# A change to a kernel

A Trainium2 kernel in raw Bass. Each change is traced through the code before it is run; then its result is given, and at the end why.

## The inputs

From the reference program:

~~~python
kernel_name = 'mk_conv_seq_d2_conv_nchw128_r2_a7c1d2'
~~~

The reference program's inputs, by name, type and shape:

~~~text
x: float32 [4, 64, 32, 32]
L0_conv_norm_w: float32 [64]
L0_conv_norm_b: float32 [64]
L0_conv_Wq: float32 [64, 64]
L0_conv_bq: float32 [64]
L0_conv_Wk: float32 [64, 64]
L0_conv_bk: float32 [64]
L0_conv_Wv: float32 [64, 64]
L0_conv_bv: float32 [64]
L0_conv_Wo: float32 [64, 64]
L0_conv_bo: float32 [64]
L1_conv_gamma: float32 [64]
L1_conv_beta: float32 [64]
L1_conv_wq: float32 [64, 64]
L1_conv_bq: float32 [64]
L1_conv_wk: float32 [64, 64]
L1_conv_bk: float32 [64]
L1_conv_wv: float32 [64, 64]
L1_conv_bv: float32 [64]
L1_conv_wo: float32 [64, 64]
L1_conv_bo: float32 [64]
~~~

## The kernel

This version passes the check below.

~~~python
from contextlib import ExitStack
import concourse.bass as bass
from concourse import mybir
ALU = mybir.AluOpType
ACT = mybir.ActivationFunctionType
AX = mybir.AxisListType
F32 = mybir.dt.float32
F32R = mybir.dt.float32r
P = 128
C = P // 2
WA = WB = 0
WQ, WK = WA, WA + C
NORM_W, NORM_B, BIAS_QK = P, P + 1, P + 2
VAL_T = P + 3
OUT_W = VAL_T + P
BIAS_O, BIAS_V = OUT_W + P, OUT_W + P + 1
LAYER_COLS = OUT_W + P + 2
EPS = (1e-5, 1e-6)
LAYERS = 2
RING = 3
CHUNKS = 4
QUARTER = P // 4
NEIGHBOUR = [lane ^ 1 for lane in range(32)]
def attention_pair(nc, x, layer_params, consts, out):
    B, _, HALF = x.shape
    N = 2 * HALF
    TILES = N // P
    UNITS = LAYERS * B
    LAST = UNITS - 1
    SCALE = float(C) ** -0.5
    JS = HALF // P
    POOL_ADDS = TILES - 2
    with ExitStack() as ctx:
        def sb(name, shape, dt=F32):
            return ctx.enter_context(nc.sbuf_tensor(name, shape, dt))
        def psum(name, shape):
            return ctx.enter_context(nc.psum_tensor(name, shape, F32))
        def sem(name):
            return ctx.enter_context(nc.semaphore(name))
        xs = sb("xs", [P, (LAYERS + 1) * B * HALF])
        layer = [sb(f"layer{n}", [P, LAYER_COLS]) for n in range(LAYERS)]
        wvo = [sb(f"wvo{n}", [P, P]) for n in range(LAYERS)]
        out_const = [sb(f"out_const{n}", [P, 1]) for n in range(LAYERS)]
        bias_q = [sb(f"bias_q{n}", [P, 1]) for n in range(LAYERS)]
        bias_k = [sb(f"bias_k{n}", [P, 1]) for n in range(LAYERS)]
        const_sb = sb("const_sb", [P, 2 * P])
        ident = const_sb[:, 0:P]
        ones = sb("ones", [P, C])
        ones_r = sb("ones_r", [P, P], F32R)
        minus_half = sb("minus_half", [P, 1])
        warm = sb("warm", [P, 1])
        stats = sb("stats", [P, 24])
        moments = sb("moments", [P, 2])
        neg_mean = sb("neg_mean", [P, 1])
        var_eps = sb("var_eps", [P, 1])
        rstd = sb("rstd", [P, 1])
        gain = sb("gain", [P, UNITS])
        shift = sb("shift", [P, UNITS])
        h = sb("h", [P, HALF])
        q_hi = [sb(f"q_hi{b}", [P, HALF], F32R) for b in range(RING)]
        q_lo = [sb(f"q_lo{b}", [P, HALF], F32R) for b in range(RING)]
        keys = [sb(f"keys{b}", [P, 2 * N], F32R) for b in range(RING)]
        full_q = sb("full_q", [P, HALF])
        full_k = sb("full_k", [P, HALF])
        q_row = [sb(f"q_row{b}", [P, HALF], F32R) for b in range(2)]
        vals = [sb(f"vals{b}", [P, HALF]) for b in range(RING)]
        part_max = [sb(f"part_max{b}", [P, 2 * TILES]) for b in range(2)]
        neg_max = sb("neg_max", [P, TILES])
        max_cols = sb("max_cols", [P, TILES * C])
        max_rows = sb("max_rows", [TILES, P], F32R)
        probs = [sb(f"probs{t}", [P, N]) for t in range(TILES)]
        prob_sum = [sb(f"prob_sum{b}", [P, N]) for b in range(2)]
        attn = [sb(f"attn{b}", [P, HALF]) for b in range(2)]
        den = sb("den", [P, HALF // 2])
        quarter_rden = sb("quarter_rden", [P, HALF // 2])
        rden = sb("rden", [P, HALF])
        ps_scores = [psum(f"ps_scores{b}", [P, N]) for b in range(2)]
        ps_max = psum("ps_max", [P, N])
        ps_attn = psum("ps_attn", [P, HALF])
        ps_misc = psum("ps_misc", [P, HALF])
        x_in = [sem(f"x_in{b}") for b in range(B)]
        params_in = [sem(f"params_in{n}") for n in range(LAYERS)]
        consts_in = sem("consts_in")
        ones_set = sem("ones_set")
        half_set = sem("half_set")
        ones_r_set = sem("ones_r_set")
        wvo_zero = sem("wvo_zero")
        rows_zero = sem("rows_zero")
        cols_zero = sem("cols_zero")
        biases_set = sem("biases_set")
        setup_mm = sem("setup_mm")
        setup_done = sem("setup_done")
        stat_step = sem("stat_step")
        var_ready = sem("var_ready")
        rstd_ready = sem("rstd_ready")
        gain_ready = sem("gain_ready")
        affine_ready = sem("affine_ready")
        h_ready = sem("h_ready")
        proj_mm = sem("proj_mm")
        q_hi_done = sem("q_hi_done")
        k_hi_done = sem("k_hi_done")
        q_full = sem("q_full")
        k_full = sem("k_full")
        q_lo_done = sem("q_lo_done")
        k_lo_done = sem("k_lo_done")
        first_k_hi = sem("first_k_hi")
        first_q_lo = sem("first_q_lo")
        first_k_lo = sem("first_k_lo")
        v_mm = sem("v_mm")
        v_copied = sem("v_copied")
        x_biased = sem("x_biased")
        hi_swapped = [sem(f"hi_swapped{b}") for b in range(RING)]
        lo_swapped = [sem(f"lo_swapped{b}") for b in range(RING)]
        max_mm = sem("max_mm")
        max_done = sem("max_done")
        max_joined = sem("max_joined")
        max_turned = sem("max_turned")
        max_staged = sem("max_staged")
        row_in = [sem(f"row_in{b}") for b in range(2)]
        scores_mm = sem("scores_mm")
        exp_done = sem("exp_done")
        pv_mm = sem("pv_mm")
        first_added = sem("first_added")
        added = sem("added")
        late_added = sem("late_added")
        den_mm = sem("den_mm")
        den_copied = sem("den_copied")
        attn_copied = sem("attn_copied")
        quarter_done = sem("quarter_done")
        rden_in = sem("rden_in")
        rden_done = sem("rden_done")
        normed = sem("normed")
        final_done = sem("final_done")
        stored = sem("stored")
        def slot(unit):
            return slice(unit * HALF, (unit + 1) * HALF)
        def chunk(c):
            return slice(c * HALF // CHUNKS, (c + 1) * HALF // CHUNKS)
        def halves():
            return (slice(0, HALF), slice(HALF, N))
        def ring_count(unit):
            return 32 * (unit // RING + 1)
        def last_row(unit):
            return 32 * (unit // 2) if unit % 2 == 0 else 32 * (unit // 2 + 1)
        HI, LO = slice(0, HALF), slice(HALF, N)
        HI_X, LO_X = slice(N, N + HALF), slice(N + HALF, 2 * N)
        LATE = prob_sum[(LAST + 1) % 2]
        EARLY = 4
        block = ctx.enter_context(nc.Block())
        @block.sync
        def _(sp):
            for b in range(B):
                sp.dma_start(xs[:, slot(b)], x[b]).then_inc(x_in[b], 16)
            def swap_hi(u):
                t = keys[u % RING]
                sp.wait_ge(k_hi_done if u else first_k_hi, u if u else 1)
                sp.dma_start(t[0:C, HI_X].bitcast(F32), t[C:P, HI].bitcast(F32)).then_inc(hi_swapped[u % RING], 16)
                sp.dma_start(t[C:P, HI_X].bitcast(F32), t[0:C, HI].bitcast(F32)).then_inc(hi_swapped[u % RING], 16)
            def swap_lo(u):
                t = keys[u % RING]
                sp.wait_ge(k_lo_done if u else first_k_lo, u if u else 1)
                sp.dma_start(t[0:C, LO_X].bitcast(F32), t[C:P, LO].bitcast(F32)).then_inc(lo_swapped[u % RING], 16)
                sp.dma_start(t[C:P, LO_X].bitcast(F32), t[0:C, LO].bitcast(F32)).then_inc(lo_swapped[u % RING], 16)
            def place_rows(u):
                sp.wait_ge(max_staged, u + 1)
                if u == 1:
                    sp.wait_ge(rows_zero, 1)
                for n in range(2):
                    row = q_row[u % 2][n * C:n * C + 1, :].bitcast(F32).rearrange("p (t n) -> p t n", t=JS)
                    sp.dma_start(row, max_rows[n * JS:(n + 1) * JS, :].bitcast(F32)).then_inc(row_in[u % 2], 16)
            def spread_rden(u):
                sp.wait_ge(quarter_done, 2 * u + 2)
                if u:
                    sp.wait_ge(normed, u)
                for block in range(4):
                    rows = slice(block * QUARTER, (block + 1) * QUARTER)
                    for c in range(2):
                        at = (block // 2 * 2 + c) * QUARTER
                        sp.dma_start(rden[rows, c * HALF // 2:(c + 1) * HALF // 2],
                                     quarter_rden[at:at + QUARTER, :]).then_inc(rden_in, 16)
            def store(image, parts):
                unit = UNITS - B + image
                for part in range(parts):
                    sp.wait_ge(final_done, unit + 1 + part)
                    cols = slice(part * HALF // parts, (part + 1) * HALF // parts)
                    at = (unit + B) * HALF
                    sp.dma_start(out[image, :, cols], xs[:, at + cols.start:at + cols.stop]).then_inc(stored, 16)
            for u in range(2):
                swap_hi(u)
                swap_lo(u)
            for w in range(UNITS):
                if w:
                    spread_rden(w - 1)
                if w + 2 < UNITS:
                    swap_hi(w + 2)
                    swap_lo(w + 2)
                if w + 1 < UNITS:
                    place_rows(w + 1)
                if w > B:
                    store(w - 1 - B, 1)
            store(B - 1, CHUNKS)
            sp.wait_ge(stored, 16 * (B - 1 + CHUNKS))
        @block.gpsimd
        def _(pool):
            pool.memset(ones[:, :], 1.0).then_inc(ones_set, 1)
            pool.memset(minus_half[:, :], -0.5).then_inc(half_set, 1)
            for n in range(LAYERS):
                pool.memset(wvo[n][:, :], 0.0).then_inc(wvo_zero, 1)
            pool.memset(max_cols[:, :], 0.0).then_inc(cols_zero, 1)
            pool.memset(ones_r[:, :].bitcast(F32), 1.0).then_inc(ones_r_set, 1)
            def root(u):
                pool.wait_ge(var_ready, u + 1)
                if u:
                    pool.wait_ge(gain_ready, u)
                pool.tensor_tensor(rstd[:, :], var_eps[:, :], minus_half[:, :], ALU.pow).then_inc(rstd_ready, 1)
            def low_parts_first():
                pool.wait_ge(q_hi_done, 1)
                pool.wait_ge(q_full, 1)
                pool.tensor_tensor(q_lo[0][:, :], full_q[:, :], q_hi[0][:, :].bitcast(F32),
                                   ALU.subtract).then_inc(first_q_lo, 1)
                pool.wait_ge(first_k_hi, 1)
                pool.wait_ge(k_full, 1)
                pool.tensor_tensor(keys[0][:, LO], full_k[:, :], keys[0][:, HI].bitcast(F32),
                                   ALU.subtract).then_inc(first_k_lo, 1)
            def add(u, t):
                pool.wait_ge(exp_done, TILES * u + t + 1)
                if t == 2:
                    pool.wait_ge(first_added, u + 1)
                else:
                    pool.wait_ge(added, POOL_ADDS * u + t - 2)
                total = prob_sum[u % 2]
                pool.tensor_tensor(total[:, :], total[:, :], probs[t][:, :], ALU.add).then_inc(added, 1)
            def finish(u):
                a = attn[u % 2]
                pool.wait_ge(rden_in, 128 * (u + 1))
                pool.wait_ge(attn_copied, u + 1)
                pool.tensor_tensor(a[:, :], a[:, :], rden[:, :], ALU.mult).then_inc(normed, 1)
                pool.wait_ge(normed, u + 1)
                pool.wait_ge(x_biased, u + 1)
                pool.tensor_tensor(xs[:, slot(u + B)], a[:, :], xs[:, slot(u)], ALU.add).then_inc(final_done, 1)
            def finish_last(u):
                a = attn[u % 2]
                at = (u + B) * HALF
                pool.wait_ge(attn_copied, u + 1)
                for c in range(CHUNKS):
                    cols = chunk(c)
                    pool.wait_ge(rden_done, c + 1)
                    pool.tensor_tensor(a[:, cols], a[:, cols], rden[:, cols], ALU.mult).then_inc(normed, 1)
                    pool.wait_ge(normed, u + c + 1)
                    pool.tensor_tensor(xs[:, at + cols.start:at + cols.stop], a[:, cols],
                                       xs[:, u * HALF + cols.start:u * HALF + cols.stop],
                                       ALU.add).then_inc(final_done, 1)
            pool.wait_ge(half_set, 1)
            root(0)
            pool.memset(q_row[1][:, :].bitcast(F32), 0.0).then_inc(rows_zero, 1)
            root(1)
            low_parts_first()
            for u in range(2, B):
                root(u)
            for w in range(UNITS):
                for t in range(2, TILES if w < LAST else EARLY):
                    add(w, t)
                    if t == 3 and w:
                        finish(w - 1)
                    if t == 5 and B <= w + 3 < UNITS:
                        root(w + 3)
            pool.wait_ge(x_biased, UNITS)
            finish_last(LAST)
        @block.scalar
        def _(act):
            act.wait_ge(half_set, 1)
            act.activation(warm[:, :], minus_half[:, :], ACT.Exp)
            act.dma_start(layer[0][:, :], layer_params[0]).then_inc(params_in[0], 16)
            act.dma_start(const_sb[:, :], consts).then_inc(consts_in, 16)
            act.dma_start(layer[1][:, :], layer_params[1]).then_inc(params_in[1], 16)
            def spread_biases(n):
                act.wait_ge(params_in[n], 16)
                for rows in (slice(0, C), slice(C, P)):
                    act.activation(bias_q[n][rows, :], layer[n][0:C, BIAS_QK:BIAS_QK + 1], ACT.Copy)
                    mm = act.activation(bias_k[n][rows, :], layer[n][C:P, BIAS_QK:BIAS_QK + 1], ACT.Copy)
                mm.then_inc(biases_set, 1)
            def apply_norm(u):
                act.wait_ge(affine_ready, u + 1)
                if u:
                    act.wait_ge(v_mm, u)
                act.activation(h[:, :], xs[:, slot(u)], ACT.Identity, bias=shift[:, u:u + 1],
                               scale=gain[:, u:u + 1]).then_inc(h_ready, 1)
            def high_q(u):
                act.wait_ge(biases_set, u // B + 1)
                act.wait_ge(proj_mm, u + 1)
                act.activation(q_hi[u % RING][:, :], ps_scores[0][:, HI], ACT.Identity,
                               bias=bias_q[u // B][:, :]).then_inc(q_hi_done, 1)
            def high_k(u):
                act.activation(keys[u % RING][:, HI], ps_scores[0][:, LO], ACT.Identity,
                               bias=bias_k[u // B][:, :]).then_inc(k_hi_done, 1)
            def whole_q(u):
                act.activation(full_q[:, :], ps_scores[0][:, HI], ACT.Identity,
                               bias=bias_q[u // B][:, :]).then_inc(q_full, 1)
            def whole_k(u):
                act.wait_ge(first_k_hi, 1)
                act.activation(full_k[:, :], ps_scores[0][:, LO], ACT.Identity,
                               bias=bias_k[u // B][:, :]).then_inc(k_full, 1)
            def copy_v(u):
                act.wait_ge(v_mm, u + 1)
                act.activation(vals[u % RING][:, :], ps_misc[:, :], ACT.Copy).then_inc(v_copied, 1)
            def bias_x(u):
                act.wait_ge(setup_done, u // B + 1)
                act.wait_ge(h_ready, u + 1)
                act.activation(xs[:, slot(u)], xs[:, slot(u)], ACT.Identity,
                               bias=out_const[u // B][:, :]).then_inc(x_biased, 1)
            def stage_first(u):
                act.wait_ge(max_turned, u + 1)
                act.activation(q_row[u % 2][:, :], ps_misc[:, :], ACT.Copy).then_inc(max_staged, 1)
            def stage_max(u):
                if u > 1:
                    act.wait_ge(row_in[(u - 1) % 2], last_row(u - 1))
                act.wait_ge(max_turned, u + 1)
                act.activation(max_rows[:, :], ps_misc[0:TILES, 0:P], ACT.Copy).then_inc(max_staged, 1)
            def exp(u, t):
                act.wait_ge(scores_mm, TILES * u + t + 1)
                if u:
                    act.wait_ge(pv_mm, TILES * (u - 1) + t + 1)
                    if t < 2:
                        act.wait_ge(first_added, u)
                    else:
                        act.wait_ge(added, POOL_ADDS * (u - 1) + t - 1)
                act.activation(probs[t][:, :], ps_scores[t % 2][:, :], ACT.Exp, scale=SCALE).then_inc(exp_done, 1)
            def copy_den(u):
                act.wait_ge(den_mm, u + 1)
                if u:
                    act.wait_ge(quarter_done, 2 * u)
                act.activation(den[:, :], ps_misc[:, 0:HALF // 2], ACT.Copy).then_inc(den_copied, 1)
            def copy_attn(u):
                act.wait_ge(pv_mm, TILES * (u + 1))
                if u >= 2:
                    act.wait_ge(final_done, u - 1)
                act.activation(attn[u % 2][:, :], ps_attn[:, :], ACT.Copy).then_inc(attn_copied, 1)
            spread_biases(0)
            apply_norm(0)
            high_q(0)
            whole_q(0)
            whole_k(0)
            copy_v(0)
            apply_norm(1)
            bias_x(0)
            spread_biases(1)
            high_q(1)
            high_k(1)
            copy_v(1)
            bias_x(1)
            stage_first(0)
            for w in range(UNITS):
                prep = w + 2 < UNITS
                exp(w, 0)
                exp(w, 1)
                if prep:
                    apply_norm(w + 2)
                if w:
                    copy_attn(w - 1)
                    copy_den(w - 1)
                exp(w, 2)
                exp(w, 3)
                if prep:
                    high_q(w + 2)
                    high_k(w + 2)
                    bias_x(w + 2)
                    copy_v(w + 2)
                exp(w, 4)
                exp(w, 5)
                if w + 1 < UNITS:
                    stage_max(w + 1)
                exp(w, 6)
                exp(w, 7)
            copy_attn(LAST)
        @block.vector
        def _(dve):
            STEPS = 6
            def own_stats(u):
                if u >= B:
                    dve.wait_ge(final_done, u - B + 1)
                else:
                    dve.wait_ge(x_in[u], 16)
                dve.bn_stats(stats[:, 0:6], xs[:, slot(u)]).then_inc(stat_step, 1)
            def group_stats(u):
                base = STEPS * u
                dve.wait_ge(stat_step, base + 1)
                dve.stream_shuffle(stats[:, 6:12], stats[:, 0:6], NEIGHBOUR).then_inc(stat_step, 1)
                dve.wait_ge(stat_step, base + 2)
                dve.tensor_copy(stats[0:C, 12:24], stats[C:P, 0:12]).then_inc(stat_step, 1)
                dve.tensor_copy(stats[C:P, 12:24], stats[0:C, 0:12]).then_inc(stat_step, 1)
                dve.wait_ge(stat_step, base + 4)
                dve.bn_aggr(moments[:, :], stats[:, :]).then_inc(stat_step, 1)
                dve.wait_ge(stat_step, base + 5)
                if u:
                    dve.wait_ge(rstd_ready, u)
                dve.tensor_scalar(var_eps[:, :], moments[:, 1:2], EPS[u // B], None, ALU.add).then_inc(var_ready, 1)
                dve.tensor_scalar(neg_mean[:, :], moments[:, 0:1], -1.0, None, ALU.mult).then_inc(stat_step, 1)
            def affine(u):
                base = STEPS * u
                p = layer[u // B]
                dve.wait_ge(params_in[u // B], 16)
                dve.wait_ge(rstd_ready, u + 1)
                dve.tensor_scalar(gain[:, u:u + 1], rstd[:, :], p[:, NORM_W:NORM_W + 1], None,
                                  ALU.mult).then_inc(gain_ready, 1)
                dve.wait_ge(gain_ready, u + 1)
                dve.wait_ge(stat_step, base + 6)
                dve.tensor_scalar(shift[:, u:u + 1], neg_mean[:, :], gain[:, u:u + 1], p[:, NORM_B:NORM_B + 1],
                                  ALU.mult, ALU.add).then_inc(affine_ready, 1)
            def high_k_first(u):
                dve.wait_ge(biases_set, 1)
                dve.wait_ge(proj_mm, u + 1)
                dve.tensor_scalar(keys[u % RING][:, HI], ps_scores[0][:, LO], bias_k[u // B][:, :], None,
                                  ALU.add).then_inc(first_k_hi, 1)
            def low_q(u):
                dve.wait_ge(q_hi_done, u + 1)
                dve.scalar_tensor_tensor(out=q_lo[u % RING][:, :], in0=ps_scores[0][:, HI],
                                         scalar=bias_q[u // B][:, :], in1=q_hi[u % RING][:, :].bitcast(F32),
                                         op0=ALU.add, op1=ALU.subtract).then_inc(q_lo_done, 1)
            def low_k(u):
                dve.wait_ge(k_hi_done, u)
                dve.scalar_tensor_tensor(out=keys[u % RING][:, LO], in0=ps_scores[0][:, LO],
                                         scalar=bias_k[u // B][:, :], in1=keys[u % RING][:, HI].bitcast(F32),
                                         op0=ALU.add, op1=ALU.subtract).then_inc(k_lo_done, 1)
            def part(u, m, ps=ps_max):
                crossed, j = divmod(m, JS)
                at = 2 * j + crossed
                dve.wait_ge(max_mm, TILES * u + m + 1)
                dve.tensor_reduce(part_max[u % 2][:, at:at + 2 * JS + 1:2 * JS],
                                  ps[:, :].rearrange("p (g n) -> p g n", g=2), AX.X, ALU.max,
                                  negate=True).then_inc(max_done, 1)
            def join(u, joined):
                dve.wait_ge(max_done, TILES * (u + 1))
                if u > 1:
                    dve.wait_ge(max_turned, u)
                dve.tensor_reduce(joined, part_max[u % 2][:, :].rearrange("p (t s) -> p t s", s=2),
                                  AX.X, ALU.min).then_inc(max_joined, 1)
            def first_add(u):
                dve.wait_ge(exp_done, TILES * u + 2)
                if u >= 2:
                    dve.wait_ge(den_mm, u - 1)
                dve.tensor_tensor(prob_sum[u % 2][:, :], probs[0][:, :], probs[1][:, :],
                                  ALU.add).then_inc(first_added, 1)
            def reciprocal(u, c):
                cols = slice(c * P, (c + 1) * P)
                if c == 0:
                    dve.wait_ge(den_copied, u + 1)
                    if u:
                        dve.wait_ge(rden_in, 128 * u)
                dve.reciprocal(quarter_rden[:, cols], den[:, cols]).then_inc(quarter_done, 1)
            def setup(n):
                dve.wait_ge(setup_mm, n + 1)
                dve.wait_ge(params_in[n], 16)
                dve.wait_ge(wvo_zero, n + 1)
                for half in range(2):
                    rows = slice(half * C, half * C + C)
                    dve.tensor_copy(wvo[n][rows, half * C:half * C + C], ps_attn[rows, 0:C])
                dve.tensor_scalar(out_const[n][:, :], ps_attn[:, C:C + 1],
                                  layer[n][:, BIAS_O:BIAS_O + 1], None, ALU.add).then_inc(setup_done, 1)
            def add_late(t):
                dve.wait_ge(exp_done, TILES * LAST + t + 1)
                if t == EARLY + 1:
                    dve.wait_ge(den_mm, LAST)
                    first = probs[EARLY]
                else:
                    dve.wait_ge(late_added, t - EARLY - 1)
                    first = LATE
                dve.tensor_tensor(LATE[:, :], first[:, :], probs[t][:, :], ALU.add).then_inc(late_added, 1)
            own_stats(0)
            group_stats(0)
            affine(0)
            setup(0)
            own_stats(1)
            group_stats(1)
            high_k_first(0)
            affine(1)
            part(0, 0, ps_max)
            part(0, 1, ps_scores[1])
            part(0, 2, ps_max)
            part(0, 3, ps_scores[1])
            part(0, 4, ps_max)
            part(0, 5, ps_scores[1])
            part(0, 6, ps_max)
            part(0, 7, ps_scores[1])
            dve.wait_ge(cols_zero, 1)
            join(0, max_cols[:, ::C])
            low_q(1)
            low_k(1)
            part(1, 0, ps_max)
            setup(1)
            part(1, 1, ps_scores[1])
            for u in range(2, B):
                own_stats(u)
                group_stats(u)
                affine(u)
            for w in range(UNITS):
                prep = w + 2 < UNITS
                nxt = w + 1 < UNITS
                if nxt:
                    part(w + 1, 2)
                if B <= w + 2 < UNITS:
                    affine(w + 2)
                if nxt:
                    part(w + 1, 3)
                first_add(w)
                if nxt:
                    part(w + 1, 4)
                if w:
                    reciprocal(w - 1, 0)
                if nxt:
                    part(w + 1, 5)
                if w:
                    reciprocal(w - 1, 1)
                if prep:
                    low_q(w + 2)
                    low_k(w + 2)
                if nxt:
                    part(w + 1, 6)
                    part(w + 1, 7)
                    join(w + 1, neg_max[:, :])
                if B <= w + 3 < UNITS:
                    own_stats(w + 3)
                if prep:
                    part(w + 2, 0)
                if B <= w + 3 < UNITS:
                    group_stats(w + 3)
                if prep:
                    part(w + 2, 1)
                if w == LAST:
                    for t in range(EARLY + 1, TILES - 1):
                        add_late(t)
            dve.wait_ge(normed, LAST)
            dve.wait_ge(den_mm, UNITS)
            for c in range(CHUNKS):
                dve.reciprocal(rden[:, chunk(c)], ps_misc[:, chunk(c)]).then_inc(rden_done, 1)
        @block.tensor
        def _(pe):
            def keep_warm(times, ps=ps_scores[1]):
                for _ in range(times):
                    pe.matmul(ps[0:C, 0:C], ones[:, :], ones[:, :], start=True, stop=True)
            def project(u):
                p = layer[u // B]
                pe.wait_ge(h_ready, u + 1)
                first, second = slice(0, C), slice(C, P)
                q, k = ps_scores[0][:, HI], ps_scores[0][:, LO]
                pe.matmul(q[first, :], p[first, WQ:WQ + C], h[first, :], start=True, stop=True)
                pe.matmul(q[second, :], p[second, WQ:WQ + C], h[second, :], start=True, stop=True)
                pe.matmul(k[second, :], p[first, WK:WK + C], h[first, :], start=True, stop=True)
                pe.matmul(k[first, :], p[second, WK:WK + C], h[second, :], start=True, stop=True).then_inc(proj_mm, 1)
            def project_v(u):
                for j in range(JS):
                    cols = slice(j * P, (j + 1) * P)
                    mm = pe.matmul(ps_misc[:, cols], h[:, cols], wvo[u // B][:, :], start=True, stop=True)
                mm.then_inc(v_mm, 1)
            def partial_max(u, m, ps=ps_max):
                crossed, j = divmod(m, JS)
                q, k = q_hi[u % RING], keys[u % RING]
                if m == 0:
                    pe.wait_ge(q_hi_done, u + 1)
                    pe.wait_ge(k_hi_done if u else first_k_hi, u if u else 1)
                if m == JS:
                    pe.wait_ge(hi_swapped[u % RING], ring_count(u))
                tile, side = slice(j * P, (j + 1) * P), HI_X if crossed else HI
                pe.matmul(ps[:, HI], q[0:C, tile], k[0:C, side], start=True, stop=True)
                pe.matmul(ps[:, LO], q[C:P, tile], k[C:P, side], start=True, stop=True).then_inc(max_mm, 1)
            def turn_first(u):
                pe.wait_ge(max_joined, u + 1)
                for j in range(JS):
                    cols = slice(j * P, (j + 1) * P)
                    for n in range(2):
                        at = (n * JS + j) * C
                        mm = pe.matmul(ps_misc[n * C:(n + 1) * C, cols], max_cols[:, at:at + C], ident,
                                       start=True, stop=True)
                mm.then_inc(max_turned, 1)
            def turn_max(u):
                pe.wait_ge(max_joined, u + 1)
                pe.transpose(ps_misc[0:TILES, 0:P], neg_max[:, :], ident).then_inc(max_turned, 1)
            def scores(u, t):
                q, ql, k, row = q_hi[u % RING], q_lo[u % RING], keys[u % RING], q_row[u % 2]
                if t == 0:
                    pe.wait_ge(lo_swapped[u % RING], ring_count(u))
                    pe.wait_ge(q_lo_done if u else first_q_lo, u if u else 1)
                g = TILES * u + t
                if g >= 2:
                    pe.wait_ge(exp_done, g - 1)
                ps = ps_scores[t % 2]
                n, j = divmod(t, JS)
                a, b = (1 - n) * N + j * P, n * N + j * P
                top, low = slice(0, C), slice(C, P)
                left, right = ps[:, HI], ps[:, LO]
                pe.matmul(left, k[top, a:a + P], q[top, :], start=True, stop=False)
                pe.matmul(right, k[low, b:b + P], q[low, :], start=True, stop=False)
                pe.matmul(left, k[top, a:a + P], ql[top, :], start=False, stop=False)
                pe.matmul(right, k[low, b:b + P], ql[low, :], start=False, stop=False)
                pe.matmul(left, k[top, a + HALF:a + HALF + P], q[top, :], start=False, stop=False)
                pe.matmul(right, k[low, b + HALF:b + HALF + P], q[low, :], start=False, stop=False)
                if t == 0:
                    if u:
                        pe.wait_ge(row_in[u % 2], last_row(u))
                    else:
                        pe.wait_ge(max_staged, 1)
                pe.matmul(left, ones_r[top, :], row[top, :], start=False, stop=True)
                pe.matmul(right, ones_r[low, :], row[low, :], start=False, stop=True).then_inc(scores_mm, 1)
            def values(u, t):
                if t == 0:
                    pe.wait_ge(v_copied, u + 1)
                    if u:
                        pe.wait_ge(attn_copied, u)
                pe.wait_ge(exp_done, TILES * u + t + 1)
                n, j = divmod(t, JS)
                v = vals[u % RING][:, j * P + n * C:j * P + n * C + C]
                for half, cols in enumerate(halves()):
                    mm = pe.matmul(ps_attn[half * C:(half + 1) * C, :], v, probs[t][:, cols],
                                   start=(t == 0), stop=(t == TILES - 1))
                mm.then_inc(pv_mm, 1)
            def denominators(u):
                pe.wait_ge(added, POOL_ADDS * (u + 1))
                for q in range(4):
                    mm = pe.matmul(ps_misc[q * QUARTER:(q + 1) * QUARTER, 0:HALF // 2], ones[:, 0:QUARTER],
                                   prob_sum[u % 2][:, q * HALF // 2:(q + 1) * HALF // 2], start=True, stop=True)
                mm.then_inc(den_mm, 1)
            def denominators_last(part):
                if part == 0:
                    pe.wait_ge(den_copied, LAST)
                    pe.wait_ge(added, POOL_ADDS * LAST + EARLY - 2)
                elif part == 1:
                    pe.wait_ge(late_added, TILES - EARLY - 2)
                else:
                    pe.wait_ge(exp_done, TILES * UNITS)
                summed = (prob_sum[LAST % 2], LATE, probs[TILES - 1])[part]
                for half, cols in enumerate(halves()):
                    mm = pe.matmul(ps_misc[half * C:(half + 1) * C, :], ones[:, :], summed[:, cols],
                                   start=(part == 0), stop=(part == 2))
                if part == 2:
                    mm.then_inc(den_mm, 1)
            def setup(n):
                p = layer[n]
                pe.wait_ge(params_in[n], 16)
                pe.matmul(ps_attn[:, 0:C], p[0:C, VAL_T:VAL_T + P], p[0:C, OUT_W:OUT_W + C], start=True, stop=True)
                pe.matmul(ps_attn[:, C:C + 1], p[0:C, OUT_W:OUT_W + P], p[0:C, BIAS_V:BIAS_V + 1],
                          start=True, stop=True).then_inc(setup_mm, 1)
            pe.wait_ge(ones_set, 1)
            keep_warm(20)
            setup(0)
            keep_warm(16)
            project(0)
            pe.wait_ge(setup_done, 1)
            project_v(0)
            partial_max(0, 0, ps_max)
            partial_max(0, 1, ps_scores[1])
            for m in range(2, 5):
                pe.wait_ge(max_done, m - 1)
                partial_max(0, m, (ps_max, ps_scores[1])[m % 2])
            pe.wait_ge(q_full, 1)
            pe.wait_ge(k_full, 1)
            project(1)
            pe.wait_ge(v_copied, 1)
            project_v(1)
            setup(1)
            for m in range(5, TILES):
                pe.wait_ge(max_done, m - 1)
                partial_max(0, m, (ps_max, ps_scores[1])[m % 2])
            pe.wait_ge(consts_in, 16)
            pe.wait_ge(v_copied, 2)
            pe.wait_ge(max_done, TILES - 1)
            partial_max(1, 0, ps_max)
            turn_first(0)
            pe.wait_ge(max_done, TILES)
            partial_max(1, 1, ps_scores[1])
            pe.wait_ge(ones_r_set, 1)
            pe.wait_ge(q_lo_done, 1)
            pe.wait_ge(k_lo_done, 1)
            for w in range(UNITS):
                prep = w + 2 < UNITS
                nxt = w + 1 < UNITS
                def next_max(m):
                    if m < TILES and nxt:
                        pe.wait_ge(max_done, TILES * (w + 1) + m)
                        partial_max(w + 1, m)
                    elif m >= TILES and prep:
                        pe.wait_ge(max_done, TILES * (w + 2) + m - TILES)
                        partial_max(w + 2, m - TILES)
                next_max(2)
                scores(w, 0)
                scores(w, 1)
                next_max(3)
                if w:
                    values(w - 1, 6)
                    values(w - 1, 7)
                    pe.wait_ge(max_staged, w + 1)
                    denominators(w - 1)
                next_max(4)
                scores(w, 2)
                scores(w, 3)
                next_max(5)
                if prep:
                    pe.wait_ge(exp_done, TILES * w + 3)
                    project(w + 2)
                values(w, 0)
                values(w, 1)
                if prep:
                    if w:
                        pe.wait_ge(den_copied, w)
                    project_v(w + 2)
                next_max(6)
                if prep:
                    pe.wait_ge(q_lo_done, w + 2)
                    pe.wait_ge(k_lo_done, w + 2)
                scores(w, 4)
                scores(w, 5)
                next_max(7)
                values(w, 2)
                values(w, 3)
                next_max(8)
                if nxt:
                    if prep:
                        pe.wait_ge(v_copied, w + 3)
                    elif w:
                        pe.wait_ge(den_copied, w)
                    turn_max(w + 1)
                scores(w, 6)
                scores(w, 7)
                next_max(9)
                values(w, 4)
                values(w, 5)
            denominators_last(0)
            values(LAST, 6)
            denominators_last(1)
            denominators_last(2)
            values(LAST, 7)
def pack_layer(np, wq, wk, bq, bk, v_rows, o_cols, bv, bo, norm_w, norm_b):
    C = wq.shape[0]
    p = np.zeros((P, LAYER_COLS), wq.dtype)
    for half, at in enumerate((WA, WB)):
        rows = slice(half * C, half * C + C)
        p[rows, at:at + C] = wq
        p[rows, at + C:at + P] = wk
        p[rows, NORM_W] = norm_w
        p[rows, NORM_B] = norm_b
        p[rows, BIAS_QK] = (bq, bk)[half]
        p[rows, BIAS_O] = bo
        p[0:C, VAL_T + half * C:VAL_T + half * C + C] = v_rows
        p[0:C, OUT_W + half * C:OUT_W + half * C + C] = o_cols
    p[0:C, BIAS_V] = bv
    return p
def kernel(**inputs):
    import numpy as np
    import concourse.bacc as bacc
    from concourse.bass_utils import run_bass_kernel_spmd
    a = {k: np.asarray(v) for k, v in inputs.items()}
    x = a["x"]
    B, C, H, W = x.shape
    half = H * W // 2
    xh = np.ascontiguousarray(x.reshape(B, C, 2, half).transpose(0, 2, 1, 3).reshape(B, 2 * C, half))
    g0 = lambda n: a["L0_conv_" + n]
    g1 = lambda n: a["L1_conv_" + n]
    layers = np.stack([
        pack_layer(np, g0("Wq"), g0("Wk"), g0("bq"), g0("bk"), g0("Wv").T, g0("Wo"), g0("bv"), g0("bo"),
                   g0("norm_w"), g0("norm_b")),
        pack_layer(np, g1("wq").T, g1("wk").T, g1("bq"), g1("bk"), g1("wv"), g1("wo").T, g1("bv"), g1("bo"),
                   g1("gamma"), g1("beta")),
    ])
    per_group = C // 32
    group = np.arange(P) % C // per_group
    consts = np.concatenate([np.eye(P), (group[:, None] == group[None, :]) / (4 * per_group)], 1).astype(np.float32)
    nc = bacc.Bacc("TRN2", target_bir_lowering=False, num_devices=1)
    arrays = {"x_dram": xh, "layers_dram": layers, "consts_dram": consts}
    aps = [nc.dram_tensor(k, v.shape, F32, kind="ExternalInput").ap() for k, v in arrays.items()]
    out = nc.dram_tensor("out_dram", xh.shape, F32, kind="ExternalOutput").ap()
    attention_pair(nc, *aps, out)
    r = run_bass_kernel_spmd(nc, [arrays], core_ids=[0])
    got = r.results[0]["out_dram"]
    return got.reshape(B, 2, C, half).transpose(0, 2, 1, 3).reshape(B, C, H, W)
~~~

## The check

Each version is built for the chip and then run in the instruction-level simulator with its race detector on. The run must end, and the outputs must be finite and agree with the reference within bounds. A version can fail by a data race, a semaphore race, a deadlock, NaN or inf, wrong values, a read of memory that it has not written, or a refusal by the build. The simulator fills memory that was never written with NaN and refuses most reads of bytes that still belong to an earlier tile.

## Change 1, to the kernel above

~~~diff
--- before.py
+++ after.py
@@ -71,7 +71,6 @@
         probs = [sb(f"probs{t}", [P, N]) for t in range(TILES)]
         prob_sum = [sb(f"prob_sum{b}", [P, N]) for b in range(2)]
         attn = [sb(f"attn{b}", [P, HALF]) for b in range(2)]
-        den = sb("den", [P, HALF // 2])
         quarter_rden = sb("quarter_rden", [P, HALF // 2])
         rden = sb("rden", [P, HALF])
         ps_scores = [psum(f"ps_scores{b}", [P, N]) for b in range(2)]
@@ -124,7 +123,6 @@
         added = sem("added")
         late_added = sem("late_added")
         den_mm = sem("den_mm")
-        den_copied = sem("den_copied")
         attn_copied = sem("attn_copied")
         quarter_done = sem("quarter_done")
         rden_in = sem("rden_in")
@@ -142,6 +140,8 @@
             return 32 * (unit // RING + 1)
         def last_row(unit):
             return 32 * (unit // 2) if unit % 2 == 0 else 32 * (unit // 2 + 1)
+        def quarter(q):
+            return slice(q * QUARTER, (q + 1) * QUARTER)
         HI, LO = slice(0, HALF), slice(HALF, N)
         HI_X, LO_X = slice(N, N + HALF), slice(N + HALF, 2 * N)
         LATE = prob_sum[(LAST + 1) % 2]
@@ -172,12 +172,10 @@
                 sp.wait_ge(quarter_done, 2 * u + 2)
                 if u:
                     sp.wait_ge(normed, u)
-                for block in range(4):
-                    rows = slice(block * QUARTER, (block + 1) * QUARTER)
-                    for c in range(2):
-                        at = (block // 2 * 2 + c) * QUARTER
-                        sp.dma_start(rden[rows, c * HALF // 2:(c + 1) * HALF // 2],
-                                     quarter_rden[at:at + QUARTER, :]).then_inc(rden_in, 16)
+                for q in (0, 2):
+                    for block in (q, q + 1):
+                        sp.dma_start(rden[quarter(block), 0:HALF // 2],
+                                     quarter_rden[quarter(q), :]).then_inc(rden_in, 16)
             def store(image, parts):
                 unit = UNITS - B + image
                 for part in range(parts):
@@ -260,9 +258,9 @@
             for w in range(UNITS):
                 for t in range(2, TILES if w < LAST else EARLY):
                     add(w, t)
-                    if t == 3 and w:
+                    if t == 4 and w:
                         finish(w - 1)
-                    if t == 5 and B <= w + 3 < UNITS:
+                    if t == 6 and B <= w + 3 < UNITS:
                         root(w + 3)
             pool.wait_ge(x_biased, UNITS)
             finish_last(LAST)
@@ -325,16 +323,19 @@
                     else:
                         act.wait_ge(added, POOL_ADDS * (u - 1) + t - 1)
                 act.activation(probs[t][:, :], ps_scores[t % 2][:, :], ACT.Exp, scale=SCALE).then_inc(exp_done, 1)
-            def copy_den(u):
-                act.wait_ge(den_mm, u + 1)
-                if u:
-                    act.wait_ge(quarter_done, 2 * u)
-                act.activation(den[:, :], ps_misc[:, 0:HALF // 2], ACT.Copy).then_inc(den_copied, 1)
             def copy_attn(u):
                 act.wait_ge(pv_mm, TILES * (u + 1))
                 if u >= 2:
                     act.wait_ge(final_done, u - 1)
                 act.activation(attn[u % 2][:, :], ps_attn[:, :], ACT.Copy).then_inc(attn_copied, 1)
+            def spread_rden(u):
+                act.wait_ge(quarter_done, 2 * u + 2)
+                if u:
+                    act.wait_ge(normed, u)
+                for q in (1, 3):
+                    for block in (q - 1, q):
+                        act.dma_start(rden[quarter(block), HALF // 2:HALF],
+                                      quarter_rden[quarter(q), :]).then_inc(rden_in, 16)
             spread_biases(0)
             apply_norm(0)
             high_q(0)
@@ -357,13 +358,15 @@
                     apply_norm(w + 2)
                 if w:
                     copy_attn(w - 1)
-                    copy_den(w - 1)
                 exp(w, 2)
                 exp(w, 3)
                 if prep:
                     high_q(w + 2)
                     high_k(w + 2)
                     bias_x(w + 2)
+                if w:
+                    spread_rden(w - 1)
+                if prep:
                     copy_v(w + 2)
                 exp(w, 4)
                 exp(w, 5)
@@ -443,10 +446,10 @@
             def reciprocal(u, c):
                 cols = slice(c * P, (c + 1) * P)
                 if c == 0:
-                    dve.wait_ge(den_copied, u + 1)
+                    dve.wait_ge(den_mm, u + 1)
                     if u:
                         dve.wait_ge(rden_in, 128 * u)
-                dve.reciprocal(quarter_rden[:, cols], den[:, cols]).then_inc(quarter_done, 1)
+                dve.reciprocal(quarter_rden[:, cols], ps_misc[:, cols]).then_inc(quarter_done, 1)
             def setup(n):
                 dve.wait_ge(setup_mm, n + 1)
                 dve.wait_ge(params_in[n], 16)
@@ -504,11 +507,9 @@
                 first_add(w)
                 if nxt:
                     part(w + 1, 4)
+                    part(w + 1, 5)
                 if w:
                     reciprocal(w - 1, 0)
-                if nxt:
-                    part(w + 1, 5)
-                if w:
                     reciprocal(w - 1, 1)
                 if prep:
                     low_q(w + 2)
@@ -517,14 +518,14 @@
                     part(w + 1, 6)
                     part(w + 1, 7)
                     join(w + 1, neg_max[:, :])
+                if prep:
+                    part(w + 2, 0)
                 if B <= w + 3 < UNITS:
                     own_stats(w + 3)
                 if prep:
-                    part(w + 2, 0)
+                    part(w + 2, 1)
                 if B <= w + 3 < UNITS:
                     group_stats(w + 3)
-                if prep:
-                    part(w + 2, 1)
                 if w == LAST:
                     for t in range(EARLY + 1, TILES - 1):
                         add_late(t)
@@ -620,7 +621,7 @@
                 mm.then_inc(den_mm, 1)
             def denominators_last(part):
                 if part == 0:
-                    pe.wait_ge(den_copied, LAST)
+                    pe.wait_ge(quarter_done, 2 * LAST)
                     pe.wait_ge(added, POOL_ADDS * LAST + EARLY - 2)
                 elif part == 1:
                     pe.wait_ge(late_added, TILES - EARLY - 2)
@@ -686,12 +687,13 @@
                 if w:
                     values(w - 1, 6)
                     values(w - 1, 7)
-                    pe.wait_ge(max_staged, w + 1)
-                    denominators(w - 1)
                 next_max(4)
                 scores(w, 2)
                 scores(w, 3)
                 next_max(5)
+                if w:
+                    pe.wait_ge(max_staged, w + 1)
+                    denominators(w - 1)
                 if prep:
                     pe.wait_ge(exp_done, TILES * w + 3)
                     project(w + 2)
@@ -699,7 +701,7 @@
                 values(w, 1)
                 if prep:
                     if w:
-                        pe.wait_ge(den_copied, w)
+                        pe.wait_ge(quarter_done, 2 * w)
                     project_v(w + 2)
                 next_max(6)
                 if prep:
@@ -714,8 +716,8 @@
                 if nxt:
                     if prep:
                         pe.wait_ge(v_copied, w + 3)
-                    elif w:
-                        pe.wait_ge(den_copied, w)
+                    else:
+                        pe.wait_ge(quarter_done, 2 * w)
                     turn_max(w + 1)
                 scores(w, 6)
                 scores(w, 7)
~~~

### Trace

1. Hunks in order.
 - SBUF tensor `den` is removed.
 - Semaphore `den_copied` is removed.
 - Helper `quarter(q)` is added, giving 32 partitions.
 - SP `spread_rden` now issues 4 DMAs, into `rden` columns 0:HALF//2, from quarters 0 and 2.
 - Pool: `finish(w - 1)` moves from `t == 3` to `t == 4`, and `root(w + 3)` from `t == 5` to `t == 6`.
 - ACT: `copy_den` is removed, and an ACT `spread_rden` is added (4 DMAs, quarters 1 and 3, upper columns), called before `copy_v`.
 - DVE: `reciprocal` reads `ps_misc` and waits on `den_mm`; both calls come after `part(w + 1, 5)`.
 - DVE: `part(w + 2, 0)` and `part(w + 2, 1)` move ahead of `own_stats` and `group_stats` respectively.
 - PE: `denominators_last(0)`, `project_v` and `turn_max` wait on `quarter_done` in place of `den_copied`.
 - PE: `denominators(w - 1)` moves behind `next_max(5)`.

2. Sizes. Eight PSUM banks hold 3 tensors of N and 2 of HALF, which fits HALF=512, N=1024, TILES=8, JS=4, POOL_ADDS=6. `own_stats(w + 3)` waits for `final_done` at w+4-B during pass w. Unit w-1 is the newest that can finish in that pass, so B=4 fits, giving UNITS=8 and LAST=7. The argument below keeps LAST symbolic where possible.

3. Removed names. Is any use of `den` or `den_copied` left? The uses were `copy_den`, `reciprocal`, `denominators_last`, the `project_v` guard and the `turn_max` guard. Every one is edited, so no name dangles.

4. Mapping of the spread. The old code sent quarter `block // 2 * 2 + c` to block `block`, column half c. For c=0, blocks 0,1 take quarter 0 and blocks 2,3 take quarter 2, which is SP's new loop. For c=1, blocks 0,1 take quarter 1 and blocks 2,3 take quarter 3, which is ACT's loop with blocks q-1 and q. The 8 DMAs add 16 each, 128 per unit, matching `rden_in, 128 * (u + 1)`.

5. Two queues share `rden_in`. Could unit u+1's increments fill unit u's count? Both queues wait `normed` at u before unit u's spread, and `normed` reaches u only after `finish(u - 1)` has seen 128*u. Increments of two units therefore never overlap. The Trainium skill's DMA page warns that partial counts say nothing about which bytes landed; here only the full count is awaited.

6. `ps_misc` ownership. In pass w, `denominators(w - 1)` follows `max_staged` at w+1, so ACT has read the preceding `turn_max(w)`. DVE then waits `den_mm` at w and reads columns 0:128 and 128:256, all 128 partitions of which the four quarter matmuls wrote. `project_v(w + 2)` waits `quarter_done` at 2w: for w=1 that is 2, both reciprocals of unit 0; for w=5 it is 10. `turn_max` in pass 6, where prep is false, waits 12. `denominators_last(0)` waits 14, unit 6's pair. ACT's `copy_v` needs `v_mm`, so it cannot meet DVE in that bank. One PSUM input and an SBUF output are legal for VectorE.

7. `quarter_rden` reuse. `reciprocal(u, 0)` waits `rden_in` at 128*u, so all 8 readers of the previous unit have finished. The new ACT wait on `quarter_done` at 2u+2 covers the writes before its reads.

8. Middle pass, w=3, looking for a cycle. PE reaches `next_max(5)`, needing DVE's part 4; DVE's reciprocals come after part 5, whose matmul precedes `denominators(2)` on PE. `denominators(2)` needs `added` at 18, all from pool pass 2. ACT's `spread_rden(2)` needs `quarter_done` 6 and `normed` 2, the latter from `finish(1)` in pool pass 2. After it, `copy_v(5)` and `exp(3, 4)` proceed; the pool's `add(3, 4)` follows and then `finish(2)`. `own_stats(6)` needs `final_done` 3, which `finish(2)` supplies. No cycle in this pass.

9. Root at `t == 6`. It needs w+3 < UNITS, so w < LAST, where t runs to 7. It waits for `group_stats(w + 3)`, which follows part(w+2,1); PE issues that after `scores(w, 7)`, which needs exp(w,5). ACT reaches that without root. This closes.

10. Finish at `t == 4`. The loop is `for t in range(2, TILES if w < LAST else EARLY)` with `EARLY = 4`, outside the edited lines. For w=1, t runs 2..7 and `finish(0)` is called. For w=6, `finish(5)` is called. For w=7=LAST, t takes 2 and 3 only. Does any other line call `finish(LAST - 1)`? After the loop there are only `pool.wait_ge(x_biased, UNITS)` and `finish_last(LAST)`. Unit 6 is never finished by the pool; with the old `t == 3` it was.

11. Consequences. `normed` receives one increment from each of units 0..5, total 6. DVE, after its loop, executes `dve.wait_ge(normed, LAST)`, needing 7. The only further `normed` increments are in `finish_last`, whose first operation waits `rden_done` at 1, and `rden_done` is incremented only by DVE reciprocals behind the `normed` wait. Pool waits on DVE and DVE on pool, for ever. SP also stops: in pass 7 `store(2, 1)` has unit 6 and waits `final_done` at 7, with 6 available.

12. Does something fail before that point? Reuse of `attn` waits `final_done` at u-1: `copy_attn(7)` needs 6, which is met. `rden` rewrites by DVE sit behind the blocked wait. In pass 7 both spreads need `normed` 6, which is met. No earlier unordered access appears.

13. Weighing. The spread, the PSUM reads and the moved matmuls are ordered. The skipped `finish(LAST - 1)` is fixed by program text, so on every schedule DVE and pool wait on each other at the tail. The forecast is a hang, before any wrong output could be compared.

Verdict before the run: it deadlocks (chance of passing: 2 in 100).

### Result

The version deadlocked.

~~~text
DeadlockException: Deadlock detected!
simulate(): machine quiescent with 13 timeline(s) still parked — deadlock:
  Core 0: PL waits for DVE, DVE waits for PL.
  Core 0: PL is stuck at I-392 (TensorTensor, kernel.py:246): rden_done (Sem158) is 0 and must be >= 1. DVE I-1250 (Reciprocal, kernel.py:535) would add 1, but comes 1 instruction after I-1249, where DVE is stuck; 3 more instructions would add to it.
  Core 0: DVE is stuck at I-1249 (EventSemaphore, just before kernel.py:535): normed (Sem159) is 6 and must be >= 7. PL I-392 (TensorTensor, kernel.py:246) would add 1, but PL is stuck at it; 3 more instructions would add to it.
  Core 0: ACT is stuck at I-2510 (Even
~~~

## Trying a fix

Steps 10 and 11 found it. The 6 in `normed` counts `finish(0)` to `finish(5)`; DVE at I-1249 needs 7, while PL at I-392, inside `finish_last`, needs `rden_done` from behind that wait. The message is cut at ACT. The pool must run `finish(LAST - 1)` before `finish_last`.

~~~diff
--- before.py
+++ after.py
@@ -263,4 +263,5 @@
                     if t == 6 and B <= w + 3 < UNITS:
                         root(w + 3)
+            finish(LAST - 1)
             pool.wait_ge(x_biased, UNITS)
             finish_last(LAST)
~~~

The added call follows `add(LAST, 3)`, so `normed` reaches 7 and `final_done` 7, releasing DVE and `store(2, 1)`. Its inputs do not depend on that release: `rden_in` at 896 comes from both spreads, which need `quarter_done` 14 and `normed` 6, and `attn_copied` 7 comes from pass 7. `root` at `t == 6` never needs the last pass. The remaining risk is an ordering fault in the new spread or PSUM reads, hidden by the hang; recounting their waits found none. Chance of passing: 90 in 100.

The patched version passed the check.

The run confirms that the seventh `normed` increment frees the tail; the patched version was not run on a chip. The patch cures the fault: the pool now emits `finish(6)` after `add(7, 3)`, where it stood before the change. Only the last pass forgoes the later place; the only waits that come back are those inside `finish`, and the rest of the change stays. A per-pass index in `if t == 4 and w:` would also serve. No hunk was tested alone.

## Why change 1 failed

The rule comes from the code: the program must emit at least as many increments as a wait needs, from instructions that do not themselves depend on that wait. Before the change, `t == 3` lay inside even the range that `EARLY` shortens for the last pass, so every pass from 1 on emitted its `finish`. A chip would hang too, since the program lacks the increment whatever the timing; that was not run.

The trace in hindsight. The forecast was right, and steps 10 and 11 decided it. One phrase in step 8 is wrong: the 18 `added` increments come from pool passes 0 to 2, six from each, and only the last six from pass 2; its conclusion stands. The deadlock message confirms LAST = 7, which gives the UNITS = 8 and B = 4 that step 2 inferred from the code. The message breaks off before SP's place, so step 11's `final_done` stall at 6 of 7 rests on the code alone. The failing run stopped before the final reciprocals; the patched version ran through them and passed, which agrees with the steps that cleared the tail.

To carry over. When a call guarded by a loop index is moved to a later index, run the loop for every pass whose range is shortened, and recount each semaphore that the call raises against the waits on it.
